# A change to a kernel

A Trainium2 kernel in Tile. Each change is traced through the code before it is run; then its result is given, and at the end why.

## The inputs

From the reference program:

~~~python
kernel_name = 'mk_seq_postln_d2_jaxref_r4_2a3e0e'
~~~

The reference program's inputs, by name, type and shape:

~~~text
L0_attn_x: float32 [8, 512, 256]
L0_attn_Wq: float32 [256, 256]
L0_attn_Wk: float32 [256, 256]
L0_attn_Wv: float32 [256, 256]
L0_attn_Wo: float32 [256, 256]
L0_ffn_w_red: float32 [256, 16]
L0_ffn_wg: float32 [8, 16]
L0_ffn_W1: float32 [8, 256, 512]
L0_ffn_b1: float32 [8, 512]
L0_ffn_W2: float32 [8, 512, 256]
L0_ffn_b2: float32 [8, 256]
L1_attn_qkv_w: float32 [256, 768]
L1_attn_qkv_b: float32 [768]
L1_attn_rq_w: float32 [256, 64]
L1_attn_rq_b: float32 [64]
L1_attn_rkv_w: float32 [256, 128]
L1_attn_rkv_b: float32 [128]
L1_attn_rout_w: float32 [64, 256]
L1_attn_rout_b: float32 [256]
L1_attn_out_w: float32 [256, 256]
L1_attn_out_b: float32 [256]
L1_attn_gl_w: float32 [16, 1]
L1_attn_gr_w: float32 [16, 1]
L1_ffn_ln_g: float32 [256]
L1_ffn_ln_b: float32 [256]
L1_ffn_bn_g: float32 [256]
L1_ffn_bn_b: float32 [256]
L1_ffn_bn_mean: float32 [256]
L1_ffn_bn_var: float32 [256]
L1_ffn_Wr: float32 [256, 8]
L1_ffn_br: float32 [8]
L1_ffn_W_down: float32 [8, 256, 64]
L1_ffn_b_down: float32 [8, 64]
L1_ffn_W_up: float32 [8, 64, 256]
L1_ffn_b_up: float32 [8, 256]
~~~

## The kernel

This version passes the check below. Parts that the changes do not touch are left out, as marked.

~~~python
from contextlib import ExitStack
import numpy as np
import concourse.bass as bass
import concourse.tile as tile
from concourse import mybir
from concourse.masks import make_identity
from concourse._compat import with_exitstack
F32 = mybir.dt.float32
BF16 = mybir.dt.bfloat16
I32 = mybir.dt.int32
AF = mybir.ActivationFunctionType
ALU = mybir.AluOpType
AX = mybir.AxisListType
PSUM = bass.MemoryType.PSUM
P = 128
S = 512
NT = S // P
D = 256
NC = D // P
HD = 16
E = 8
HID = 512
NHC = HID // P
B = 8
T = B * S
NSLOT = T // P + E - 1
LD = 64
NLAT = 64
LH = 4
FH = 64
EPS = 1e-5
BIG = 1.0e30
QSCALE = 0.25
SHIFT = 40.0
ORDERED = {
# ... lines 36 to 38 left out
SHARE0 = 1.1
SHARE1 = 1.9
@with_exitstack
def postln_d2_kernel(ctx: ExitStack, tc: tile.TileContext, a, out):
# ... lines 43 to 45 left out
    const = ctx.enter_context(tc.tile_pool(name="const", bufs=1))
    wts = ctx.enter_context(tc.tile_pool(name="wts", bufs=1))
    tok = ctx.enter_context(tc.tile_pool(name="tok", bufs=4))
    feat = ctx.enter_context(tc.tile_pool(name="feat", bufs=4))
    tmp = ctx.enter_context(tc.tile_pool(name="tmp", bufs=4))
    ppool = ctx.enter_context(tc.tile_pool(name="ppool", bufs=4))
    qkp = ctx.enter_context(tc.tile_pool(name="qkp", bufs=3))
    evp = ctx.enter_context(tc.tile_pool(name="evp", bufs=2))
    junkp = ctx.enter_context(tc.tile_pool(name="junkp", bufs=1))
    dram = ctx.enter_context(tc.tile_pool(name="dram", bufs=2, space=bass.MemoryType.DRAM))
    small = ctx.enter_context(tc.tile_pool(name="small", bufs=2))
    ps_a = ctx.enter_context(tc.tile_pool(name="ps_a", bufs=5, space=PSUM))
    ps_v = ctx.enter_context(tc.tile_pool(name="ps_v", bufs=1, space=PSUM))
    ps_f = ctx.enter_context(tc.tile_pool(name="ps_f", bufs=2, space=PSUM))
    def bank_a():
        return ps_a.tile([P, S], F32, tag="a", name="bank_a")
    def bank_v():
        return ps_v.tile([P, S], F32, tag="v", name="bank_v")
    def bank_f():
        return ps_f.tile([P, S], F32, tag="f", name="bank_f")
    def load(shape, src, name, eng=None, pool=wts):
        t = pool.tile(shape, F32, tag=name, name=name)
        (eng or nc.sync).dma_start(t, src)
        return t
    def rows(ap):
        return ap.rearrange("(c p) n -> p c n", p=P)
    def column(ap):
        return ap.rearrange("(c p) -> p c", p=P)
    def spread(ap, n):
        return ap.unsqueeze(0).to_broadcast([P, n])
    def tokens(ap):
        return ap.rearrange("(t p) d -> p t d", p=P)
    ident = const.tile([P, P], F32, tag="ident", name="ident")
    make_identity(nc, ident)
    def load_x(b):
        t = tok.tile([P, NT, D], F32, tag="k", name="x_sb")
        nc.sync.dma_start(t, tokens(a["x"][b]))
        return t
    x_next = load_x(0)
    wqkv0 = wts.tile([P, NC, 3 * D], F32, tag="wqkv", name="wqkv0")
# ... lines 86 to 109 left out
    neghalf = const.tile([P, 1], F32, tag="neghalf", name="neghalf")
    nc.gpsimd.memset(neghalf, -0.5)
    vps = []
    for i in range(2):
        vp = const.tile([P, NT, D // HD, 2 * HD], F32, tag=f"vp{i}", name=f"vp{i}")
        nc.gpsimd.memset(vp, 1.0)
        vps.append(vp)
    mxs = []
    for g in range(2):
        mx = const.tile([P, NT, 4, 2 * HD], F32, tag=f"mx{g}", name=f"mx{g}")
# ... lines 120 to 122 left out
    zero = const.tile([32, 64], F32, tag="zero", name="zero")
    nc.gpsimd.memset(zero, 0.0)
    den_d, rec_d = [], []
    for i in range(2):
        den_d.append(dram.tile([2, 4, S], F32, tag=f"den{i}", name=f"den{i}", bufs=1))
        rec = dram.tile([2, 4, 2, S], F32, tag=f"rec{i}", name=f"rec{i}", bufs=1)
        for par in range(2):
# ... lines 130 to 133 left out
    ones = const.tile([P, P], F32, tag="ones", name="ones")
    nc.gpsimd.memset(ones, 1.0)
    oh = const.tile([P, B, NT, E], F32, tag="oh", name="oh")
    score = const.tile([P, B, NT], F32, tag="score", name="score")
    place = const.tile([P, B, NT], F32, tag="place", name="place")
    run = const.tile([P, E], F32, tag="run", name="run")
    nc.vector.tensor_copy(run, iotae)
    ys = dram.tile([NSLOT * P, D], F32, tag="ys", name="ys", bufs=1)
    x1d = dram.tile([T + 1, D], F32, tag="x1d", name="x1d", bufs=1)
    nc.sync.dma_start(x1d[T:, :].rearrange("r (h k) -> (r h) k", k=64), zero[0:4, :])
    order = dram.tile([E * T, 1], F32, tag="order", name="order", bufs=1)
    free = tmp.tile([P, S], F32, tag="t", name="free")
    nc.gpsimd.memset(free, float(T))
    nc.sync.dma_start(order.rearrange("(p k) u -> p (k u)", p=P), free[:, 0 : E * T // P])
    def rsqrt_eps(dst, src, n):
        nc.gpsimd.tensor_scalar(dst, src, EPS, 1.0, ALU.add, ALU.mult)
        nc.gpsimd.tensor_tensor(dst, dst, neghalf.to_broadcast([P, n]), ALU.pow)
    wgsq = small.tile([E, HD], F32, tag="wgsq", name="wgsq")
    nc.vector.tensor_tensor(wgsq, wg, wg, ALU.mult)
    wgn = small.tile([E, 1], F32, tag="wgn", name="wgn")
    nc.vector.tensor_reduce(wgn, wgsq, AX.X, ALU.add)
    half = small.tile([E, 1], F32, tag="half", name="half")
# ... lines 156 to 162 left out
    wgT = const.tile([HD, E], F32, tag="wgT", name="wgT")
    nc.vector.tensor_copy(wgT, wgps[0:HD, 0:E])
    waiting = []
    queue = []
    debt = [0.0]
    turn = [0]
    def later(units, fn):
        waiting.append([units, fn])
    def step(gen):
        try:
            debt[0] -= next(gen)
            return True
        except StopIteration:
            queue.remove(gen)
            return False
    def other(share):
        for w in list(waiting):
            w[0] -= 1
            if w[0] <= 0:
                waiting.remove(w)
                w[1]()
        debt[0] = min(debt[0] + share, 2.0 * share)
        while queue and debt[0] > 0:
            turn[0] ^= 1
            step(queue[turn[0] % min(2, len(queue))])
    def finish(gen):
        while gen in queue:
            step(gen)
    def drain():
        while waiting or queue:
            while waiting:
                waiting.pop(0)[1]()
            if queue:
                step(queue[0])
        debt[0] = 0.0
    def to_features(src, dst):
        for c in range(NC):
            pt = bank_f()
            for t in range(NT):
                nc.tensor.transpose(
                    pt[:, t * P : (t + 1) * P], src[:, t, c * P : (c + 1) * P], ident
                )
            nc.scalar.copy(dst[:, c, :], pt)
            yield 0.8
    def project_T(dst_ps, w, col, xT, m=P):
        for kc in range(NC):
            nc.tensor.matmul(
                dst_ps, w[:, kc, col : col + m], xT[:, kc, :],
                start=(kc == 0), stop=(kc == NC - 1),
            )
    def layernorm(dst, src):
        mv = small.tile([P, NT, 2], F32, tag="mv", name="mv")
        for t in range(NT):
            st = small.tile([P, 6], F32, tag="st", name="st", bufs=4)
            nc.vector.bn_stats(st, src[:, t, :])
            nc.vector.bn_aggr(mv[:, t, :], st)
            if t == 1:
                yield 0.4
        rs = small.tile([P, NT], F32, tag="rs", name="rs")
        rsqrt_eps(rs, mv[:, :, 1], NT)
        nm = small.tile([P, NT], F32, tag="nm", name="nm")
        nc.gpsimd.tensor_tensor(nm, mv[:, :, 0], rs, ALU.mult)
        nc.gpsimd.tensor_scalar(nm, nm, -1.0, 1.0, ALU.mult, ALU.mult)
        yield 0.5
        for t in range(NT):
            nc.scalar.activation(
                dst[:, t, :], src[:, t, :], AF.Identity, bias=nm[:, t : t + 1],
                scale=rs[:, t : t + 1],
            )
            if t % 2 == 1:
                yield 0.4
    def values(vp, w, col, xT, bias):
        for tt in range(NT // 2):
            ps = bank_f()
            for i in range(2):
                t = 2 * tt + i
                for kc in range(NC):
                    nc.tensor.matmul(
                        ps[:, i * D : (i + 1) * D], xT[:, kc, t * P : (t + 1) * P],
                        w[:, kc, col : col + D], start=(kc == 0), stop=(kc == NC - 1),
                    )
            sv = ps.rearrange("p (t g u d) -> p t g u d", t=2, u=2, d=HD)
            dv = vp[:, 2 * tt : 2 * tt + 2].rearrange("p t (g u) d -> p t g u d", u=2)
            for u in range(2):
                dst, src = dv[:, :, :, u, u * HD : (u + 1) * HD], sv[:, :, :, u, :]
                if bias is None:
                    nc.scalar.copy(dst, src)
                else:
                    bv = bias.rearrange("p (g u d) -> p g u d", u=2, d=HD)[:, :, u, :]
                    nc.vector.tensor_tensor(
                        dst, src, bv.unsqueeze(1).to_broadcast([P, 2, D // HD // 2, HD]), ALU.add
                    )
            yield 1.8
    def scores_max(lay, seq, g, unit, u):
        c, par = g // 2, g % 2
        qk, mx = seq["qk"][c], mxs[par]
        col = HD * (1 - par)
        banks = [bank_a() for _ in range(2)]
        at = 0
        for qt in unit:
            k0, nk = lay["keys"][qt]
            for j in range(2):
                st = slice(64 * u + 32 * j, 64 * u + 32 * j + 32)
                nc.tensor.matmul(
                    banks[j][:, at : at + nk], qk[st, 0, par, qt * P : (qt + 1) * P],
                    qk[st, 1, par, k0 : k0 + nk], start=True, stop=True, skip_group_check=True,
                )
            at += nk
        at = 0
        for qt in unit:
            nk = lay["keys"][qt][1]
            for j in range(2):
                junk = junkp.tile([P, S], F32, tag="junk", name="junk")
                nc.vector.tensor_tensor_reduce(
                    out=junk[:, 0:nk], in0=banks[j][:, at : at + nk], in1=lay["mask"](nk),
                    scale=1.0, scalar=-3.0e38, op0=ALU.add, op1=ALU.max,
                    accum_out=mx[:, qt, 2 * u + j, col : col + 1],
                )
            at += nk
    def take_max(seq, g):
        c, par = g // 2, g % 2
        mt = bank_f()
        for qt in range(NT):
            nc.tensor.transpose(
                mt[:, qt * P : (qt + 1) * P], mxs[par][:, qt].rearrange("p s r -> p (s r)"), ident
            )
        q = seq["qk"][c][:, 0, par, :]
        nc.vector.scalar_tensor_tensor(q, mt, -1.0, q, ALU.mult, ALU.add)
    def weights(lay, seq, g, unit):
        c, par = g // 2, g % 2
        qk = seq["qk"][c]
        banks = [bank_a() for _ in range(4)]
        at = 0
        for kt in unit:
            q0, nq = lay["queries"][kt]
            for s in range(4):
                st = slice(32 * s, 32 * s + 32)
                nc.tensor.matmul(
                    banks[s][:, at : at + nq], qk[st, 1, par, kt * P : (kt + 1) * P],
                    qk[st, 0, par, q0 : q0 + nq], start=True, stop=True, skip_group_check=True,
                )
            at += nq
        pts = [ppool.tile([P, 2, S], F32, tag="p", name="pT") for _ in range(2)]
        for s in range(4):
            nc.scalar.activation(pts[s // 2][:, s % 2, 0:at], banks[s][:, 0:at], AF.Exp)
        for pT in pts:
            for view, pattern, base, ck in lay["select"](unit, pT):
                nc.gpsimd.affine_select(
                    view, view, pattern, ALU.is_ge, 0.0, base=base, channel_multiplier=ck
                )
        return pts
    def weighted(lay, seq, g, unit, pts, av):
        c, par = g // 2, g % 2
        at = 0
        for kt in unit:
            q0, nq = lay["queries"][kt]
            for s in range(4):
                nc.tensor.matmul(
                    av[32 * s : 32 * s + 32, q0 : q0 + nq],
                    seq["vp"][:, kt, 8 * c + 2 * s + par, :], pts[s // 2][:, s % 2, at : at + nq],
                    start=(kt == 0), stop=(kt == lay["last"]), skip_group_check=True,
                )
            at += nq
    def normalise(seq, c, ev):
        den, rec = den_d[c], rec_d[c]
        for par in range(2):
            nc.sync.dma_start(den[par], ev[16 * (1 - par) :: 32, par, :])
        dn = small.tile([64, 64], F32, tag="dn", name="dn")
        nc.sync.dma_start(dn, den.rearrange("p s (h k) -> (p s h) k", k=64))
        parts = []
        def reciprocals():
            rc = evp.tile([P, 2, S], F32, tag="rc", name="rc", bufs=1)
            parts.append(rc)
            nc.vector.tensor_scalar(dn, dn, 1e-30, None, ALU.max)
            nc.vector.reciprocal(dn, dn)
            for par in range(2):
                nc.sync.dma_start(
                    rec[par, :, par, :].rearrange("s (h k) -> s h k", k=64),
                    dn[32 * par : 32 * par + 32, :],
                )
                nc.sync.dma_start(
                    rc[:, par, :],
                    rec[par].rearrange("s z q -> (s z) q").unsqueeze(1).to_broadcast([8, 16, S]),
                )
            later(4, product)
        def product():
            rc = parts[0]
            nc.gpsimd.tensor_tensor(ev[:, 0, :], ev[:, 0, :], rc[:, 0, :], ALU.mult)
            nc.vector.tensor_tensor(ev[:, 1, :], ev[:, 1, :], rc[:, 1, :], ALU.mult)
            later(1, total)
        def total():
            nc.vector.tensor_tensor(seq["oT"][:, c, :], ev[:, 0, :], ev[:, 1, :], ALU.add)
            seq["done"] += 1
        later(5, reciprocals)
    def attention(lay, seqs, prepare, conclude, share):
        groups = [(b, g) for b in range(nb) for g in range(4)]
        def begin(b):
            seqs[b] = {"done": 0}
            gen = prepare(b, seqs[b])
            queue.append(gen)
            return gen
        nu = len(lay["k_units"])
        steps = [(n, k) for n in range(len(groups)) for k in range(nu)]
        ready = {0: begin(0)}
        def maxima(i):
            n, k = steps[i]
            b, g = groups[n]
            finish(ready[b])
            for u in range(2):
                scores_max(lay, seqs[b], g, lay["q_units"][k], u)
                yield
        late = []
        def products():
            seq, g, unit, pts, av = late.pop()
            weighted(lay, seq, g, unit, pts, av)
            if unit is not lay["k_units"][-1]:
                return
            if g % 2 == 0:
                seq["ev"] = evp.tile([P, 2, S], F32, tag="ev", name="ev")
            nc.scalar.copy(seq["ev"][:, g % 2, :], av)
            if g % 2 == 1:
                normalise(seq, g // 2, seq["ev"])
        for i in range(nu + 1):
            for _ in maxima(i):
                pass
        take_max(seqs[0], 0)
        for i, (n, k) in enumerate(steps):
            b, g = groups[n]
            seq = seqs[b]
            if k == 0 and g == 0:
                if b + 1 < nb:
                    ready[b + 1] = begin(b + 1)
                if b > 0:
                    queue.append(conclude(b - 1, seqs[b - 1]))
                seq["oT"] = feat.tile([P, NC, S], F32, tag="f", name="oT")
            unit = lay["k_units"][k]
            pts = weights(lay, seq, g, unit)
            other(share)
            ahead = maxima(i + nu + 1) if i + nu + 1 < len(steps) else iter(())
            next(ahead, None)
            if late:
                products()
            next(ahead, None)
            if k == 0:
                av = bank_v()
            late.append((seq, g, unit, pts, av))
            other(share)
            if k == nu - 1 and n + 1 < len(groups):
                take_max(seqs[groups[n + 1][0]], groups[n + 1][1])
            if lay["third"]:
                other(share)
        products()
        drain()
        queue.append(conclude(nb - 1, seqs[nb - 1]))
        drain()
    def project_residual(oT, w, x):
# ... lines 419 to 430 left out
    def first_argmax(dl, oh, n):
        eq = small.tile([P, n, E], F32, tag="eq", name="eq")
        nc.vector.tensor_scalar(eq, dl, 0.0, None, ALU.is_equal)
        io = iota8.unsqueeze(1).to_broadcast([P, n, E])
        nc.vector.tensor_tensor(eq, eq, io, ALU.mult)
        mn = small.tile([P, n], F32, tag="mn", name="mn")
        nc.vector.tensor_reduce(mn, eq, AX.X, ALU.min)
        if oh is not None:
            nc.vector.tensor_tensor(oh, io, mn.unsqueeze(2).to_broadcast([P, n, E]), ALU.is_equal)
        return mn
    def indirect(out, out_index, in_, in_index):
        return nc.gpsimd.indirect_dma_start(
            out=out, in_=in_,
            out_offset=out_index if out_index is None else bass.IndirectOffsetOnAxis(ap=out_index, axis=0),
            in_offset=in_index if in_index is None else bass.IndirectOffsetOnAxis(ap=in_index, axis=0),
        )
    lay0 = {
        "last": 2, "third": False, "mask": lambda nk: maskc[:, S - nk :],
        "keys": [(0, (qt + 1) * P) for qt in range(NT)],
        "queries": [(kt * P, S - kt * P) for kt in range(NT)],
        "q_units": [(3,), (2, 0), (1,)], "k_units": [(0,), (1, 3), (2,)],
        "select": lambda unit, pT: [
            (pT[:, :, at : at + P], [[0, 2], [1, P]], 0, -1)
            for at in ((0, S - P) if len(unit) > 1 else (0,))
        ],
    }
    def layer0_prepare(b, seq):
        nonlocal x_next
        seq["x"] = x = x_next
        if b + 1 < nb:
            x_next = load_x(b + 1)
        xT = feat.tile([P, NC, S], F32, tag="f", name="xT")
        yield from to_features(x, xT)
        seq["qk"] = []
        for c in range(NC):
            qk = qkp.tile([P, 2, 2, S], F32, tag="qk", name="qk")
            seq["qk"].append(qk)
            for j, (w, scale) in enumerate(((wq0, QSCALE), (wk0, 1.0))):
                ps = bank_f()
                project_T(ps, w, c * P, xT)
                raw = tmp.tile([P, S], F32, tag="t", name="raw")
                nc.scalar.activation(raw, ps, AF.Copy, scale=scale)
                rc = tmp.tile([P, S], F32, tag="t", name="rcos")
                nc.gpsimd.tensor_tensor(rc, raw, cos, ALU.mult)
                yield 1.8
                rp = bank_f()
                nc.tensor.matmul(rp, rot, raw, start=True, stop=True)
                rs = tmp.tile([P, S], F32, tag="t", name="rsin")
                nc.vector.tensor_tensor(rs, rp, sin, ALU.mult)
                yield 0.9
                nc.vector.tensor_tensor(rs, rs, rc, ALU.add)
                for par in range(2):
                    if j == 0:
                        nc.gpsimd.tensor_scalar(
                            qk[:, j, par, :], rs, pm[:, par : par + 1], 1.0, ALU.mult, ALU.mult
                        )
                    else:
                        nc.gpsimd.tensor_scalar(
                            qk[:, j, par, :], rs, pm[:, par : par + 1], pm[:, 2 + par : 3 + par],
                            ALU.mult, ALU.add,
                        )
# ... lines 492 to 494 left out
    def layer0_conclude(b, seq):
        x1 = seq["x"]
        while seq["done"] < NC:
            yield SHARE0
        yield from project_residual(seq["oT"], wo0, x1)
        yield from layernorm(x1, x1)
        nc.sync.dma_start(tokens(x1d[b * S : (b + 1) * S, :]), x1)
        xT = feat.tile([P, NC, S], F32, tag="f", name="x1T")
        yield from to_features(x1, xT)
        xr = bank_f()
        project_T(xr[0:HD, :], wred, 0, xT, HD)
        xr_sb = tmp.tile([P, S], F32, tag="t", name="xr_sb")
        nc.scalar.copy(xr_sb[0:HD, :], xr[0:HD, :])
        yield 1.8
        lg = bank_f()
        for t in range(NT):
            nc.tensor.matmul(
                lg[:, t * E : (t + 1) * E], xr_sb[0:HD, t * P : (t + 1) * P], wgT,
                start=True, stop=True,
            )
        lgv = lg[:, 0 : NT * E].rearrange("p (t e) -> p t e", e=E)
        mx = small.tile([P, NT], F32, tag="lmx", name="lmx")
        nc.vector.tensor_reduce(mx, lgv, AX.X, ALU.max)
        dl = small.tile([P, NT, E], F32, tag="dl", name="dl")
        nc.vector.tensor_tensor(dl, lgv, mx.unsqueeze(2).to_broadcast([P, NT, E]), ALU.subtract)
        ex = small.tile([P, NT, E], F32, tag="ex", name="ex")
        nc.scalar.activation(ex, dl, AF.Exp)
        first_argmax(dl, oh[:, b], NT)
        yield 0.8
        den = small.tile([P, NT], F32, tag="rden", name="rden")
# ... lines 525 to 527 left out
        rk = bank_f()
        nc.tensor.matmul(rk[:, 0 : NT * E], tri, ohf, start=True, stop=False, skip_group_check=True)
        for t in range(1, NT):
            nc.tensor.matmul(
                rk[:, t * E : NT * E], ones, ohf[:, 0 : (NT - t) * E], start=False,
                stop=(t == NT - 1), skip_group_check=True,
            )
        tot = rk[:, NT * E : 2 * NT * E]
        nc.tensor.matmul(tot, ones, ohf, start=True, stop=True, skip_group_check=True)
        rank = small.tile([P, NT, E], F32, tag="rank", name="rank")
        nc.vector.tensor_tensor(
# ... lines 539 to 543 left out
        pi = small.tile([P, NT], I32, tag="pi", name="pi")
        for t in range(NT):
            nc.gpsimd.tensor_copy(pi[:, t : t + 1], place[:, b, t : t + 1])
            ins = indirect(order, pi[:, t : t + 1], tid[:, b * NT + t : b * NT + t + 1], None).ins
            tc.declare_no_dep(ins, group="order", reason="no two tokens have the same place")
            tc.add_to_no_dep_group("order", ins)
        more = small.tile([P, E], F32, tag="more", name="more")
# ... lines 551 to 553 left out
    def layer0_slots(w1, w2):
        def one(shape, name, dt=F32):
            return const.tile(shape, dt, tag=name, name=name)
        def over(ap, n):
            return ap.unsqueeze(1).to_broadcast([P, n, E])
        b2b = qkp.tile([P, 2, 2, S], F32, tag="qk", name="b2b").rearrange("p a b (u d) -> p (a b u) d", d=D)
        nc.sync.dma_start(b2b, a["b2"].unsqueeze(0).to_broadcast([P, E, D]))
        cnt = one([P, E], "cnt")
        nc.vector.tensor_tensor(cnt, run, iotae, ALU.subtract)
        big = ppool.tile([P, 2, S], F32, tag="p", name="big")
# ... lines 564 to 588 left out
        listed = ppool.tile([P, 2, S], F32, tag="p", name="listed")
        indirect(listed[:, 0, 0:P], None, order.rearrange("(r k) u -> r (k u)", k=P), rowi)
        diag = tmp.tile([P, S], F32, tag="t", name="diag")
# ... lines 592 to 601 left out
        def fetch(j):
            xgs[j] = tmp.tile([P, S], F32, tag="t", name="xg")
            indirect(xgs[j][:, 0:D], None, x1d, ri[:, j : j + 1])
# ... lines 605 to 617 left out
        def gathered(j):
            pt = bank_v()
            for c in range(NC):
                nc.tensor.transpose(
                    pt[:, c * P : (c + 1) * P], xgs[j][:, c * P : (c + 1) * P], ident
                )
            nc.scalar.copy(xgs[j][:, D:S], pt[:, 0:D])
        def hidden(j):
            ps = pss[j] = [bank_a(), bank_a()]
            for kc in range(NC):
                nc.tensor.matmul(
                    ps[0], xgs[j][:, D + kc * P : D + (kc + 1) * P],
                    w1[:, bass.ds(es[j], 1), kc, :].rearrange("p e h -> p (e h)"),
                    start=(kc == 0), stop=(kc == NC - 1),
                )
            hgs[j] = ppool.tile([P, 2, S], F32, tag="p", name="hg")
            nc.vector.tensor_copy(hgs[j][:, 0, :], ps[0])
        def activated(j):
            h, g, ps = hgs[j][:, 0, :], hgs[j][:, 1, :], pss[j]
            for hc in range(NHC):
                nc.tensor.transpose(ps[1][:, hc * P : (hc + 1) * P], h[:, hc * P : (hc + 1) * P], ident)
            for hc in range(NHC):
                nc.scalar.activation(
                    g[:, hc * P : (hc + 1) * P], ps[1][:, hc * P : (hc + 1) * P], AF.Gelu,
                    bias=b1j[:, j, hc : hc + 1],
                )
        def outputs(j):
# ... lines 645 to 652 left out
            y = tok.tile([P, NT, D], F32, tag="k", name="yj")[:, 0, :]
# ... lines 654 to 658 left out
        def expert(j):
            es[j] = nc.values_load(
                ei[0:1, j : j + 1],
                engines=[mybir.EngineType.PE, mybir.EngineType.DVE],
                min_val=0, max_val=E - 1,
            )
# ... lines 665 to 686 left out
        nc.vector.tensor_tensor(yi, shs, place.rearrange("p b t -> p (b t)"), ALU.add)
        return yi
    with tc.tile_pool(name="experts", bufs=1) as experts:
        w1 = experts.tile([P, E, NC, HID], F32, tag="w1", name="w1")
        w2 = experts.tile([P, NHC, E, D], F32, tag="w2", name="w2")
        for e in range(E):
            nc.sync.dma_start(w1[:, e], rows(a["W1"][e]))
            nc.scalar.dma_start(w2[:, :, e, :], rows(a["W2"][e]))
        with tc.manual_schedule(engines=ORDERED):
            attention(lay0, {}, layer0_prepare, layer0_conclude, SHARE0)
            wqkv = load([P, NC, 3 * D], rows(a["qkv_w"]), "wqkv")
            wo1 = load([P, NC, D], rows(a["out_w"]), "wo")
            yi = layer0_slots(w1, w2)
    w1p = ctx.enter_context(tc.tile_pool(name="w1p", bufs=1))
    tok1 = ctx.enter_context(tc.tile_pool(name="tok1", bufs=5))
    zt1 = ctx.enter_context(tc.tile_pool(name="zt1", bufs=2))
    rem1 = ctx.enter_context(tc.tile_pool(name="rem1", bufs=3))
    def load1(shape, src, name):
        return load(shape, src, name, pool=w1p)
    bqk = load1([P, 4], column(a["qkv_b"][0 : 2 * D]), "bqk")
    bvb = load1([P, D], spread(a["qkv_b"][2 * D : 3 * D], D), "bvb")
# ... lines 708 to 722 left out
    glr = w1p.tile([P, 2], F32, tag="glr", name="glr")
    for h in range(P // HD):
        nc.sync.dma_start(glr[h * HD : (h + 1) * HD, 0:1], a["gl_w"])
        nc.sync.dma_start(glr[h * HD : (h + 1) * HD, 1:2], a["gr_w"])
    lng = load1([P, NC], column(a["ln_g"]), "lng")
    lnb = load1([P, NC], column(a["ln_b"]), "lnb")
# ... lines 729 to 735 left out
    qsc = w1p.tile([P, 2], F32, tag="qsc", name="qsc")
    nc.vector.tensor_scalar(qsc, pm[:, 0:2], QSCALE, None, ALU.mult)
    qkb = w1p.tile([P, 2, NC, 2], F32, tag="qkb", name="qkb")
# ... lines 739 to 744 left out
    gl = w1p.tile([P, P], F32, tag="gl", name="gl")
    gr = w1p.tile([P, P], F32, tag="gr", name="gr")
    nc.vector.tensor_scalar(gl, hblk, glr[:, 0:1], None, ALU.mult)
    nc.vector.tensor_scalar(gr, hblk, glr[:, 1:2], None, ALU.mult)
    bna = w1p.tile([P, NC], F32, tag="bna", name="bna")
    rsqrt_eps(bna, bnv, NC)
    nc.vector.tensor_tensor(bna, bna, bng, ALU.mult)
    def window(unit, pT):
        v = pT.rearrange("p j (a w k) -> p j a w k", w=2, k=P)
        n = sum(kt < NT - 1 for kt in unit)
        return [
            (v[:, :, :, 0, :], [[0, 2], [0, 2], [1, P]], -1, -1),
            (v[:, :, 0:n, 1, :], [[0, 2], [0, n], [-P, P]], -1, P + 1),
        ]
    lay1 = {
        "last": NT - 1, "third": True, "mask": lambda nk: maskw if nk > P else maskw0,
        "keys": [(0, P)] + [((qt - 1) * P, 2 * P) for qt in range(1, NT)],
        "queries": [(kt * P, 2 * P) for kt in range(NT - 1)] + [((NT - 1) * P, P)],
        "q_units": [(1, 2), (3, 0)], "k_units": [(0, 1), (2, 3)],
        "select": window,
    }
    def latent(xT, seq):
        pool = small.tile([P, NC, 2, NLAT], F32, tag="pool", name="pool", bufs=1)
        nc.vector.tensor_reduce(
            pool[:, :, 0, :], xT.rearrange("p c (l k) -> p c l k", k=S // NLAT), AX.X, ALU.add
        )
        nc.gpsimd.tensor_copy(pool[:, :, 1, :], pool[:, :, 0, :])
        ps = bank_f()
        project_T(ps[0:LD, :], rqw, 0, xT, LD)
        rq = tmp.tile([P, S], F32, tag="t", name="rq")
        nc.scalar.activation(rq[0:LD, :], ps[0:LD, :], AF.Identity, bias=rqb, scale=QSCALE)
        yield 1.8
        ps = bank_f()
# ... lines 778 to 782 left out
        for kc in range(NC):
            nc.tensor.matmul(
                ps[:, P : P + LD], pool[:, kc].rearrange("p u l -> p (u l)"),
                rkvw[:, kc, LD : 2 * LD], start=(kc == 0), stop=(kc == NC - 1),
                skip_group_check=True,
            )
        rk = small.tile([LD, NLAT], F32, tag="rk", name="rk", bufs=1)
        nc.scalar.activation(rk, ps[0:LD, 0:NLAT], AF.Identity, bias=rkb, scale=NLAT / S)
        rv = small.tile([P, LD], F32, tag="rv", name="rv", bufs=1)
        nc.vector.scalar_tensor_tensor(rv, ps[:, P : P + LD], NLAT / S, rvb, ALU.mult, ALU.add)
        kbd = small.tile([LD, LH, NLAT], F32, tag="kbd", name="kbd", bufs=1)
# ... lines 794 to 797 left out
        rvbd = small.tile([P, 2, LD], F32, tag="rvbd", name="rvbd", bufs=1)
# ... lines 799 to 803 left out
        for tt in range(NT // 2):
            sc = bank_f()
            for i in range(2):
                t = 2 * tt + i
                nc.tensor.matmul(
                    sc[:, i * D : (i + 1) * D], rq[0:LD, t * P : (t + 1) * P],
                    kbd.rearrange("p h l -> p (h l)"), start=True, stop=True,
                )
            pl = tmp.tile([P, S], F32, tag="t", name="pl")
            pls.append(pl)
            p4 = pl.rearrange("p (t h l) -> p t h l", t=2, h=LH)
            for i in range(2):
# ... lines 816 to 820 left out
            mx = small.tile([P, 2 * LH], F32, tag="mx", name="lat_mx", bufs=2)
            p8 = pl.rearrange("p (h l) -> p h l", l=NLAT)
            nc.vector.tensor_reduce(mx, p8, AX.X, ALU.max)
            nc.vector.tensor_tensor(
                p8, p8, mx.unsqueeze(2).to_broadcast([P, 2 * LH, NLAT]), ALU.subtract
            )
            nc.scalar.activation(pl, pl, AF.Exp)
            yield 0.1
            den = small.tile([P, 2 * LH], F32, tag="den", name="lat_den", bufs=2)
            nc.vector.tensor_reduce(den, p8, AX.X, ALU.add)
            nc.vector.reciprocal(den, den)
            if tt == 0:
                nc.vector.tensor_scalar(den[:, 0:LH], den[:, 0:LH], rowm[:, 1:2], None, ALU.mult)
            nc.gpsimd.tensor_tensor(
                p8, p8, den.unsqueeze(2).to_broadcast([P, 2 * LH, NLAT]), ALU.mult
            )
            yield 0.1
        plT = rem1.tile([P, 2, S], F32, tag="plT", name="plT", bufs=1)
# ... lines 839 to 852 left out
        lat = tmp.tile([P, S], F32, tag="t", name="lat")
        nc.scalar.copy(lat[0:LD, :], ps[0:LD, :])
        yield 1.8
        rem = seq["rem"] = rem1.tile([P, NC, S], F32, tag="rem", name="rem")
        for c in range(NC):
            ps = bank_f()
            nc.tensor.matmul(
                ps, routw[:, c * P : (c + 1) * P], lat[0:LD, :], start=True, stop=True
            )
            nc.scalar.activation(rem[:, c, :], ps, AF.Identity, bias=routb[:, c : c + 1])
            yield 0.9
    fetched = {}
    def layer1_fetch(b):
        x2 = tok1.tile([P, NT, D], F32, tag="k1", name="x2")
        nc.sync.dma_start(x2, tokens(x1d[b * S : (b + 1) * S, :]))
        yg = tok.tile([P, NT, D], F32, tag="k", name="yg")
        for t in range(NT):
            indirect(yg[:, t, :], None, ys, yi[:, b * NT + t : b * NT + t + 1])
        return x2, yg
    def layer1_prepare(b, seq):
        if b == 0:
            fetched[0] = layer1_fetch(0)
        x2, yg = fetched.pop(b)
        seq["x"] = x2
        if b == 0:
# ... lines 878 to 884 left out
        yield 0.2
        xT = feat.tile([P, NC, S], F32, tag="f", name="x2T")
        yield from to_features(x2, xT)
        nc.gpsimd.tensor_tensor(x2, x2, ob.unsqueeze(1).to_broadcast([P, NT, D]), ALU.add)
        seq["qk"] = []
        for c in range(NC):
            qk = qkp.tile([P, 2, 2, S], F32, tag="qk", name="qk")
            seq["qk"].append(qk)
            for j, scale in enumerate((qsc, pm)):
                ps = bank_f()
                project_T(ps, wqkv, j * D + c * P, xT)
                for par in range(2):
                    nc.scalar.activation(
                        qk[:, j, par, :], ps, AF.Identity,
                        bias=qkb[:, j, c, par : par + 1], scale=scale[:, par : par + 1],
                    )
                yield 1.8
# ... lines 902 to 906 left out
    def layer1_conclude(b, seq):
        oT, rem, x3 = seq["oT"], seq["rem"], seq["x"]
        while seq["done"] < NC:
            yield SHARE1
        for c in range(NC):
            z = bank_f()
            nc.tensor.matmul(z, gl, oT[:, c, :], start=True, stop=False)
            nc.tensor.matmul(z, gr, rem[:, c, :], start=False, stop=True)
            g = tmp.tile([P, S], F32, tag="t", name="g")
            nc.scalar.activation(g, z, AF.Tanh, scale=0.5)
            nc.gpsimd.tensor_tensor(oT[:, c, :], oT[:, c, :], rem[:, c, :], ALU.subtract)
            yield 1.8
            nc.vector.tensor_scalar(g, g, 0.5, 0.5, ALU.mult, ALU.add)
            nc.vector.tensor_tensor(oT[:, c, :], oT[:, c, :], g, ALU.mult)
            nc.gpsimd.tensor_tensor(oT[:, c, :], oT[:, c, :], rem[:, c, :], ALU.add)
            yield 0.1
        yield from project_residual(oT, wo1, x3)
        yield from layernorm(x3, x3)
        zn = tok.tile([P, NT, D], F32, tag="k", name="zn")
        yield from layernorm(zn, x3)
        zT = zt1.tile([P, NC, S], F32, tag="z", name="zT")
        zs = small.tile([P, NC], F32, tag="zs", name="zs")
        for c in range(NC):
# ... lines 930 to 934 left out
            nc.scalar.activation(
                zT[:, c, :], pt, AF.Identity, bias=lnb[:, c : c + 1], scale=lng[:, c : c + 1],
                accum_out=zs[:, c : c + 1],
            )
            yield 0.8
# ... lines 940 to 942 left out
        zb = tmp.tile([P, S], F32, tag="t", name="zb")
# ... lines 944 to 953 left out
        l1 = small.tile([P, E], F32, tag="l1", name="l1")
        nc.vector.tensor_tensor(l1, lg[:, 0:E], br, ALU.add)
        yield 0.4
        mx = small.tile([P, 1], F32, tag="l1mx", name="l1mx")
        nc.vector.tensor_reduce(mx, l1, AX.X, ALU.max)
        nc.vector.tensor_scalar(l1, l1, mx, None, ALU.subtract)
        ie = first_argmax(l1.unsqueeze(1), None, 1)
        fi = small.tile([P, 4], F32, tag="fi", name="fi")
# ... lines 962 to 965 left out
        ii = small.tile([P, 4], I32, tag="ii", name="ii")
        nc.vector.tensor_copy(ii, fi)
        wd = small.tile([P, NC, FH], F32, tag="wd", name="wd", bufs=1)
        for kc in range(NC):
            indirect(wd[:, kc, :], None, wdown, ii[:, kc : kc + 1])
        bd = small.tile([FH, 1], F32, tag="bd", name="bd", bufs=1)
        indirect(bd, None, bdown, ii[0:FH, 2:3])
        wu = small.tile([FH, D], F32, tag="wu", name="wu", bufs=1)
        indirect(wu, None, wup, ii[0:FH, 2:3])
        bu = small.tile([P, D], F32, tag="bu", name="bu", bufs=1)
        indirect(bu, None, bup, ii[:, 3:4])
        ex = small.tile([P, E], F32, tag="l1ex", name="l1ex")
        gate = small.tile([P, 1], F32, tag="gate", name="gate")
        nc.scalar.activation(ex, l1, AF.Exp, accum_out=gate)
        nc.vector.reciprocal(gate, gate)
        yield 0.5
        later(4, lambda: queue.append(layer1_expert(b, x3, zn, zT, wd, bd, wu, bu, gate)))
    def layer1_expert(b, x3, y, zT, wd, bd, wu, bu, gate):
        ps = bank_f()
        project_T(ps[0:FH, :], wd, 0, zT, FH)
        hT = tmp.tile([P, S], F32, tag="t", name="hT")
        nc.scalar.activation(hT[0:FH, :], ps[0:FH, :], AF.Relu, bias=bd)
        yield 1.8
        for tt in range(NT // 2):
            ps = bank_f()
            for i in range(2):
                t = 2 * tt + i
                nc.tensor.matmul(
                    ps[:, i * D : (i + 1) * D], hT[0:FH, t * P : (t + 1) * P], wu,
                    start=True, stop=True,
                )
            yt = y[:, 2 * tt : 2 * tt + 2, :]
# ... lines 998 to 1005 left out
            )
            yield 1.0
        yield from layernorm(y, y)
        nc.sync.dma_start(tokens(out[b]), y)
        yield 0.1
    with tc.manual_schedule(engines=ORDERED):
        attention(lay1, {}, layer1_prepare, layer1_conclude, SHARE1)
def _constants():
    f = np.float32
    inv = (1.0 / np.power(f(10000.0), np.arange(0, HD, 2, dtype=f) / f(HD))).astype(f)
    ang = np.arange(S, dtype=f)[:, None] * inv[None, :]
    ang = np.tile(np.repeat(ang, 2, axis=1), (1, P // HD)).T
    rot = np.zeros((P, P), f)
    for i in range(0, P, 2):
        rot[i + 1, i] = -1.0
        rot[i, i + 1] = 1.0
    p = np.arange(P)
    maskc = np.zeros((P, S), f)
    maskc[:, S - P :] = np.where(p[None, :] > p[:, None], -BIG, 0.0)
    maskw = np.zeros((P, 2 * P), f)
    maskw[:, :P] = np.where((p[None, :] >= p[:, None]) & (p[None, :] >= 1), 0.0, -BIG)
    maskw[:, P:] = np.where(p[None, :] < p[:, None], 0.0, -BIG)
    maskw0 = maskw[:, P:].copy()
    maskw0[0, 0] = 0.0
    odd = p % 32 >= HD
    one = np.stack([(p % 32) // 2 == HD // 2, p % 32 < 2], axis=1).astype(f)
    pm = np.concatenate([np.stack([~odd, odd], axis=1).astype(f), one], axis=1)
    pos = np.arange(NT)[None, :] * P + p[:, None]
    maskl = np.where(np.arange(NLAT)[None, None, :] < (pos // (S // NLAT))[:, :, None], 0.0, -BIG)
    rowm = np.stack([p >= 1, p >= S // NLAT], axis=1)
    rvblk = np.zeros((P, 2, LD), f)
    for i in range(2):
        for u in range(2):
            h = 2 * i + u
            rvblk[u * NLAT : (u + 1) * NLAT, i, h * HD : (h + 1) * HD] = 1.0
    c = {
        "c_cos": np.cos(ang), "c_sin": np.sin(ang), "c_rot": rot,
        "c_pm": pm, "c_maskw0": maskw0,
        "c_maskc": maskc, "c_maskw": maskw, "c_maskl": maskl, "c_rowm": rowm,
        "c_latblk": np.arange(LD)[:, None] // HD == np.arange(LH)[None, :],
        "c_rvblk": rvblk,
        "c_hblk": p[:, None] // HD == p[None, :] // HD,
        "c_iota8": np.broadcast_to(np.arange(E) - E, (P, E)),
        "c_iotap": p[:, None],
        "c_tri": p[:, None] < p[None, :],
        "c_iotae": np.broadcast_to(np.arange(E) * T, (P, E)),
        "c_iotam": np.broadcast_to(np.arange(T // P) * P, (P, T // P)),
        "c_cum": np.broadcast_to(np.arange(E)[None, :] <= np.arange(E)[:, None], (P, E, E)),
        "c_tid": p[:, None] + np.arange(B * NT)[None, :] * P,
    }
    return {k: np.ascontiguousarray(v, dtype=f) for k, v in c.items()}
_NAMES = {
    "x": "L0_attn_x", "w_red": "L0_ffn_w_red", "wg": "L0_ffn_wg", "W1": "L0_ffn_W1",
# ... lines 1059 to 1068 left out
_TRANSPOSED = {
    "wqT": "L0_attn_Wq", "wkT": "L0_attn_Wk", "wvT": "L0_attn_Wv", "woT": "L0_attn_Wo",
}
def kernel(**inputs):
# ... lines 1073 to 1082 left out
    for k, v in arrays.items():
        feed[f"in_{k}"] = v
        aps[k] = nc.dram_tensor(f"in_{k}", v.shape, mybir.dt.from_np(v.dtype), kind="ExternalInput").ap()
    out = nc.dram_tensor("out_0", arrays["x"].shape, F32, kind="ExternalOutput").ap()
    with tile.TileContext(nc) as tc:
        postln_d2_kernel(tc, aps, out)
    r = _run(nc, [feed], core_ids=[0])
    return r.results[0]["out_0"]
~~~

## The check

Each version is built for the chip and then run in the instruction-level simulator with its race detector on. The run must end, and the outputs must be finite and agree with the reference within bounds. A version can fail by a data race, a semaphore race, a deadlock, NaN or inf, wrong values, a read of memory that it has not written, or a refusal by the build. The simulator fills memory that was never written with NaN and refuses most reads of bytes that still belong to an earlier tile. Tile gives a tile its slot at its first write; tiles of one tag take their slots in the order in which the code first writes them, while other ready work may be reordered; a deadlock over slots is found when the kernel is built.

## Change 1, to the kernel above

~~~diff
--- before.py
+++ after.py
@@ -253,32 +253,58 @@
                         dst, src, bv.unsqueeze(1).to_broadcast([P, 2, D // HD // 2, HD]), ALU.add
                     )
             yield 1.8
-    def scores_max(lay, seq, g, unit, u):
-        c, par = g // 2, g % 2
-        qk, mx = seq["qk"][c], mxs[par]
-        col = HD * (1 - par)
-        banks = [bank_a() for _ in range(2)]
-        at = 0
-        for qt in unit:
-            k0, nk = lay["keys"][qt]
-            for j in range(2):
-                st = slice(64 * u + 32 * j, 64 * u + 32 * j + 32)
-                nc.tensor.matmul(
-                    banks[j][:, at : at + nk], qk[st, 0, par, qt * P : (qt + 1) * P],
-                    qk[st, 1, par, k0 : k0 + nk], start=True, stop=True, skip_group_check=True,
-                )
-            at += nk
-        at = 0
-        for qt in unit:
-            nk = lay["keys"][qt][1]
-            for j in range(2):
-                junk = junkp.tile([P, S], F32, tag="junk", name="junk")
-                nc.vector.tensor_tensor_reduce(
-                    out=junk[:, 0:nk], in0=banks[j][:, at : at + nk], in1=lay["mask"](nk),
-                    scale=1.0, scalar=-3.0e38, op0=ALU.add, op1=ALU.max,
-                    accum_out=mx[:, qt, 2 * u + j, col : col + 1],
-                )
-            at += nk
+    def scores(lay, top, low, u):
+        products, banks = [], []
+        for side, work in enumerate((top, low)):
+            if work is None:
+                continue
+            seq, g, unit = work
+            qk, par = seq["qk"][g // 2], g % 2
+            pair = u if side == 0 else 1 - u
+            mine = [bank_a() for _ in range(2)]
+            banks.append(mine)
+            at = 0
+            for i, t in enumerate(unit):
+                x0, nx = lay["keys" if side == 0 else "queries"][t]
+                for j in range(2):
+                    st = slice(64 * pair + 32 * j, 64 * pair + 32 * j + 32)
+                    products.append((
+                        i, mine[j][:, at : at + nx], qk[st, side, par, t * P : (t + 1) * P],
+                        qk[st, 1 - side, par, x0 : x0 + nx],
+                    ))
+                at += nx
+        for i in range(2):
+            for part, dst, lhsT, rhs in products:
+                if part == i:
+                    nc.tensor.matmul(dst, lhsT, rhs, start=True, stop=True, skip_group_check=True)
+        if top is not None:
+            seq, g, unit = top
+            mx, col = mxs[g % 2], HD * (1 - g % 2)
+            mine = banks.pop(0)
+            at = 0
+            for qt in unit:
+                nk = lay["keys"][qt][1]
+                for j in range(2):
+                    junk = junkp.tile([P, S], F32, tag="junk", name="junk")
+                    nc.vector.tensor_tensor_reduce(
+                        out=junk[:, 0:nk], in0=mine[j][:, at : at + nk], in1=lay["mask"](nk),
+                        scale=1.0, scalar=-3.0e38, op0=ALU.add, op1=ALU.max,
+                        accum_out=mx[:, qt, 2 * u + j, col : col + 1],
+                    )
+                at += nk
+        if low is None:
+            return None
+        seq, g, unit = low
+        mine = banks.pop(0)
+        n = sum(lay["queries"][kt][1] for kt in unit)
+        pT = ppool.tile([P, 2, S], F32, tag="p", name="pT")
+        for j in range(2):
+            nc.scalar.activation(pT[:, j, 0:n], mine[j][:, 0:n], AF.Exp)
+        for view, pattern, base, ck in lay["select"](unit, pT):
+            nc.gpsimd.affine_select(
+                view, view, pattern, ALU.is_ge, 0.0, base=base, channel_multiplier=ck
+            )
+        return pT
     def take_max(seq, g):
         c, par = g // 2, g % 2
         mt = bank_f()
@@ -288,29 +314,6 @@
             )
         q = seq["qk"][c][:, 0, par, :]
         nc.vector.scalar_tensor_tensor(q, mt, -1.0, q, ALU.mult, ALU.add)
-    def weights(lay, seq, g, unit):
-        c, par = g // 2, g % 2
-        qk = seq["qk"][c]
-        banks = [bank_a() for _ in range(4)]
-        at = 0
-        for kt in unit:
-            q0, nq = lay["queries"][kt]
-            for s in range(4):
-                st = slice(32 * s, 32 * s + 32)
-                nc.tensor.matmul(
-                    banks[s][:, at : at + nq], qk[st, 1, par, kt * P : (kt + 1) * P],
-                    qk[st, 0, par, q0 : q0 + nq], start=True, stop=True, skip_group_check=True,
-                )
-            at += nq
-        pts = [ppool.tile([P, 2, S], F32, tag="p", name="pT") for _ in range(2)]
-        for s in range(4):
-            nc.scalar.activation(pts[s // 2][:, s % 2, 0:at], banks[s][:, 0:at], AF.Exp)
-        for pT in pts:
-            for view, pattern, base, ck in lay["select"](unit, pT):
-                nc.gpsimd.affine_select(
-                    view, view, pattern, ALU.is_ge, 0.0, base=base, channel_multiplier=ck
-                )
-        return pts
     def weighted(lay, seq, g, unit, pts, av):
         c, par = g // 2, g % 2
         at = 0
@@ -357,7 +360,7 @@
     def attention(lay, seqs, prepare, conclude, share):
         groups = [(b, g) for b in range(nb) for g in range(4)]
         def begin(b):
-            seqs[b] = {"done": 0}
+            seqs[b] = {"done": 0, "group": 0}
             gen = prepare(b, seqs[b])
             queue.append(gen)
             return gen
@@ -365,12 +368,12 @@
         steps = [(n, k) for n in range(len(groups)) for k in range(nu)]
         ready = {0: begin(0)}
         def maxima(i):
+            if i >= len(steps):
+                return None
             n, k = steps[i]
             b, g = groups[n]
             finish(ready[b])
-            for u in range(2):
-                scores_max(lay, seqs[b], g, lay["q_units"][k], u)
-                yield
+            return seqs[b], g, lay["q_units"][k]
         late = []
         def products():
             seq, g, unit, pts, av = late.pop()
@@ -383,8 +386,8 @@
             if g % 2 == 1:
                 normalise(seq, g // 2, seq["ev"])
         for i in range(nu + 1):
-            for _ in maxima(i):
-                pass
+            for u in range(2):
+                scores(lay, maxima(i), None, u)
         take_max(seqs[0], 0)
         for i, (n, k) in enumerate(steps):
             b, g = groups[n]
@@ -395,14 +398,15 @@
                 if b > 0:
                     queue.append(conclude(b - 1, seqs[b - 1]))
                 seq["oT"] = feat.tile([P, NC, S], F32, tag="f", name="oT")
+            seq["group"] = g
             unit = lay["k_units"][k]
-            pts = weights(lay, seq, g, unit)
+            low = (seq, g, unit)
+            pts = [None, None]
+            pts[1] = scores(lay, maxima(i + nu + 1), low, 0)
             other(share)
-            ahead = maxima(i + nu + 1) if i + nu + 1 < len(steps) else iter(())
-            next(ahead, None)
             if late:
                 products()
-            next(ahead, None)
+            pts[0] = scores(lay, maxima(i + nu + 1), low, 1)
             if k == 0:
                 av = bank_v()
             late.append((seq, g, unit, pts, av))
@@ -444,6 +448,7 @@
             out_offset=out_index if out_index is None else bass.IndirectOffsetOnAxis(ap=out_index, axis=0),
             in_offset=in_index if in_index is None else bass.IndirectOffsetOnAxis(ap=in_index, axis=0),
         )
+    seqs0, seqs1 = {}, {}
     lay0 = {
         "last": 2, "third": False, "mask": lambda nk: maskc[:, S - nk :],
         "keys": [(0, (qt + 1) * P) for qt in range(NT)],
@@ -463,6 +468,8 @@
         yield from to_features(x, xT)
         seq["qk"] = []
         for c in range(NC):
+            while c > 0 and b > 0 and seqs0[b - 1]["group"] < 2:
+                yield SHARE0
             qk = qkp.tile([P, 2, 2, S], F32, tag="qk", name="qk")
             seq["qk"].append(qk)
             for j, (w, scale) in enumerate(((wq0, QSCALE), (wk0, 1.0))):
@@ -693,7 +700,7 @@
             nc.sync.dma_start(w1[:, e], rows(a["W1"][e]))
             nc.scalar.dma_start(w2[:, :, e, :], rows(a["W2"][e]))
         with tc.manual_schedule(engines=ORDERED):
-            attention(lay0, {}, layer0_prepare, layer0_conclude, SHARE0)
+            attention(lay0, seqs0, layer0_prepare, layer0_conclude, SHARE0)
             wqkv = load([P, NC, 3 * D], rows(a["qkv_w"]), "wqkv")
             wo1 = load([P, NC, D], rows(a["out_w"]), "wo")
             yi = layer0_slots(w1, w2)
@@ -888,6 +895,8 @@
         nc.gpsimd.tensor_tensor(x2, x2, ob.unsqueeze(1).to_broadcast([P, NT, D]), ALU.add)
         seq["qk"] = []
         for c in range(NC):
+            while c > 0 and b > 0 and seqs1[b - 1]["group"] < 2:
+                yield SHARE1
             qk = qkp.tile([P, 2, 2, S], F32, tag="qk", name="qk")
             seq["qk"].append(qk)
             for j, scale in enumerate((qsc, pm)):
@@ -1009,7 +1018,7 @@
         nc.sync.dma_start(tokens(out[b]), y)
         yield 0.1
     with tc.manual_schedule(engines=ORDERED):
-        attention(lay1, {}, layer1_prepare, layer1_conclude, SHARE1)
+        attention(lay1, seqs1, layer1_prepare, layer1_conclude, SHARE1)
 def _constants():
     f = np.float32
     inv = (1.0 / np.power(f(10000.0), np.arange(0, HD, 2, dtype=f) / f(HD))).astype(f)
~~~

### Trace

1. The hunks in order.
   - `scores_max` becomes `scores(lay, top, low, u)`, which also does the weights' products for one pair of strips. It takes tag "a" banks, "junk", and one "p" tile per call.
   - `weights` goes.
   - `begin` adds `"group": 0`.
   - `maxima` returns a tuple or None and is no longer a generator.
   - The preamble calls `scores(..., None, u)`.
   - The main loop sets `seq["group"] = g` and fills `pts[1]`, then `pts[0]`.
   - `seqs0, seqs1` are created and passed to `attention`.
   - Both prepares get a spin before the second "qk" tile.

2. Operands of `scores`. For the top, side = 0: lhsT is `qk[st, 0, par, t*P...]` and rhs is `qk[st, 1, par, x0...]`, the old maxima product. For the low, side = 1: lhsT is `qk[st, 1, ...]`, rhs `qk[st, 0, ...]` with `lay["queries"]`, the old weights product. `pair = u if side == 0 else 1 - u`: u=0 gives the low strips 64 and 96, stored in `pts[1]`; u=1 gives 0 and 32, stored in `pts[0]`. `weighted` reads `pts[s // 2][:, s % 2]`, so s=2,3 come from pair 1. The indices agree.

3. Is every product issued? `for i in range(2)` covers units of at most two entries. In lay0 the units are (3,), (2,0), (1,) and (0,), (1,3), (2,); in lay1 all hold two. Widths: (2,0) gives 384+128 = 512; (1,3) gives 384+128 = 512; lay1's (0,1) gives 256+256, and (2,3) gives 256+128. All fit the 512 columns of one bank.

4. Row tiles and banks. The Trainium skill's PSUM page says two TensorE writes from different row tiles of one tiling mode into one bank × quadrant collide. Could the interleaved order do that? Each `mine[j]` takes only strip `64*pair + 32*j`, so one bank sees one row tile, and live tiles have different banks. A later tile in the same slot must wait for the release after its DVE or ACT reader. `start=True` on the second part clears the bits of the first but leaves its data; nothing accumulates on either. This suspicion ends there.

5. Bank slots. One call holds four of five tag "a" banks. Creation order is top 0, 1, low 0, 1, and part 0 writes in the same order. The next call needs four: one free, three released by the reduces and exps of the previous call, all earlier in program order. No consumer of a call's bank is issued after a later call.

6. "p" slots. At step i, `pts[1]` is written while the two tiles of step i-1 await `products()`: three live. Then `products()` reads them, and `pts[0]` follows. At most three of four are needed. Both entries are filled before `late.append`, so `weighted` never meets None.

7. Maxima against `take_max`. With nu=3, step i issues the top of step i+4. The last unit of group n+1 has index 3n+5, issued at i = 3n+1; `take_max(n+1)` is issued at 3n+2. With nu=2 the last is 2n+3, issued at i = 2n, before 2n+1. At the step of `take_max(n+1)` the top is already group n+2, k=0. It writes `mxs` of the parity of n, whose `take_max(n)` transposes were issued one group earlier, so Tile orders the overwrite. Group n+2 always has the other c, or the next sequence, so its q is not yet shifted. The preamble covers i = 0..nu before `take_max(seqs[0], 0)`.

8. Can the new spin hang the build? `finish` is `while gen in queue: step(gen)`, which never advances `group`. In layer 0, `finish(ready[b+1])` is first reached at i+4 = 12(b+1), so i = 12b+8, which is g=2, k=2. In layer 1, i+3 = 8(b+1) gives i = 8b+5, which is g=2, k=1. `seq["group"] = g` stands before `scores(lay, maxima(...), ...)` and has been 2 since the group's k=0. The condition `< 2` is therefore false. Inside `other`, each spin subtracts SHARE0 or SHARE1, positive, so `debt[0] > 0` ends. Sequence 0 is exempt through `b > 0`.

9. The "qk" slots: three. Tile (b+1, 1) replaces (b, 0), read by groups 0 and 1. The last such read is the low call u=1 at g=1, k=nu-1, issued before `group` becomes 2. So the guard puts the new tile after every reader. Tile (b+1, 0) replaces (b-1, 1), whose last low product precedes `begin(b+1)`. Both waits point backwards.

10. `maxima` is now evaluated before the low products, so the rest of a prepare is issued before them. Does it destroy what they read? At i = 12b+8 the low reads (b, 1), while the prepare writes (b+1, 1) in the slot of (b, 0). Which values tile the prepare writes is in left-out lines of layer0_prepare and layer1_prepare and is not judged.

11. Pacing. The spin uses up budget, chiefly in layer 1. There prepare reaches the guard after about 0.1+1.7+0.2+1.6+3.6 = 7.2 units, and the guard opens at call 12. `finish` then drives `debt` negative and holds conclude(b-1) back. Could a held slot then be wanted by an earlier instruction? "f": oT(b-1), oT(b), oT(b+1) and xT(b+2) are four of four when conclude(b-1) lags. "rem" has three; conclude(b-1) uses its tile at its start, long before rem(b+2).

12. A tight place is `wd`, bufs=1: the expert of b-1 must be issued near or before the end of conclude(b). In a middle trip expert(b-1) enters the first two places once the prepare has been finished, and alternates with conclude(b). Its read of `wd` is its first action. In the last sequence no prepare competes, about 45 units of budget, so the backlog shrinks before `drain`. The layer1_conclude and layer1_expert lines left out prevent an exact count; the margin is estimated, not proved.

13. Other x tiles: load x(b+3) may wait in the sync queue for the transposes of x(b-1). Those transposes need no later sync DMA once the `x1d` store has been issued, which layernorm's end does early in conclude. The exact unit count depends on project_residual, partly left out.

14. New names: `seqs0` and `seqs1` are bound before either prepare runs, and `begin` fills them with `group`. `seqs0[b - 1]` exists for b > 0. The exps read PSUM on ScalarE, and the selects are on SBUF by GpSimd, legal both.

15. Weighing: indices, banks and order all close. The riskiest new access is the write of the second "qk" tile over (b, 0), closed by `seqs0[b - 1]["group"] < 2` and its twin. What remains is a slot deadlock from the altered pacing, possible but not shown. The forecast is a pass.

Verdict before the run: it passes the check (chance of passing: 79 in 100).

### Result

The version passed the check. It also gave the right result on a Trainium2 chip.

## Why change 1 passed

A near version deadlocked:

~~~text
DeadlockException: Deadlock detected!
Tile x2_11234 (needed by I-11235, InstDMACopy from kernel.py::870) is waiting for a slot of tag 'k1' of pool 'tok1' (bufs=5); all of that tag's slots are held by x2_10267, x2_8163, x2_8255, x2_8817, x2_9526.
Tile qk_10124 (needed by I-10128, InstActivation from kernel.py::900) is waiting for a slot of tag 'qk' (without tag= or offset=, a tile's tag is its name) of pool 'qkp' (bufs=3); all of that tag's slots are held by qk_10038, qk_9442, qk_9501.
Tile bank_f_10166 (needed by I-10167, InstMatmult from kernel.py::935) is waiting for a slot of tag 'f' of pool 'ps_f' (bufs=2); all of that tag's slots are held by bank_f_10125, bank_f_10132.
[cut]
~~~

From that version to this one:

~~~diff
--- before.py
+++ after.py
@@ -361,5 +361,5 @@
         groups = [(b, g) for b in range(nb) for g in range(4)]
         def begin(b):
-            seqs[b] = {"done": 0}
+            seqs[b] = {"done": 0, "group": 0}
             gen = prepare(b, seqs[b])
             queue.append(gen)
@@ -399,4 +399,5 @@
                     queue.append(conclude(b - 1, seqs[b - 1]))
                 seq["oT"] = feat.tile([P, NC, S], F32, tag="f", name="oT")
+            seq["group"] = g
             unit = lay["k_units"][k]
             low = (seq, g, unit)
@@ -448,4 +449,5 @@
             in_offset=in_index if in_index is None else bass.IndirectOffsetOnAxis(ap=in_index, axis=0),
         )
+    seqs0, seqs1 = {}, {}
     lay0 = {
         "last": 2, "third": False, "mask": lambda nk: maskc[:, S - nk :],
@@ -467,4 +469,6 @@
         seq["qk"] = []
         for c in range(NC):
+            while c > 0 and b > 0 and seqs0[b - 1]["group"] < 2:
+                yield SHARE0
             qk = qkp.tile([P, 2, 2, S], F32, tag="qk", name="qk")
             seq["qk"].append(qk)
@@ -697,5 +701,5 @@
             nc.scalar.dma_start(w2[:, :, e, :], rows(a["W2"][e]))
         with tc.manual_schedule(engines=ORDERED):
-            attention(lay0, {}, layer0_prepare, layer0_conclude, SHARE0)
+            attention(lay0, seqs0, layer0_prepare, layer0_conclude, SHARE0)
             wqkv = load([P, NC, 3 * D], rows(a["qkv_w"]), "wqkv")
             wo1 = load([P, NC, D], rows(a["out_w"]), "wo")
@@ -892,4 +896,6 @@
         seq["qk"] = []
         for c in range(NC):
+            while c > 0 and b > 0 and seqs1[b - 1]["group"] < 2:
+                yield SHARE1
             qk = qkp.tile([P, 2, 2, S], F32, tag="qk", name="qk")
             seq["qk"].append(qk)
@@ -1013,5 +1019,5 @@
         yield 0.1
     with tc.manual_schedule(engines=ORDERED):
-        attention(lay1, {}, layer1_prepare, layer1_conclude, SHARE1)
+        attention(lay1, seqs1, layer1_prepare, layer1_conclude, SHARE1)
 def _constants():
     f = np.float32
~~~

The easiest place to break is the write of the second "qk" tile of sequence b+1. Pool `qkp` has `bufs=3`, so that tile takes the slot of tile (b, 0), which groups 0 and 1 of sequence b read. The last reader is the low half of `scores(lay, maxima(i + nu + 1), low, 1)` at g=1, k=nu-1. It now stands after the step's first `other(share)`, and `other` advances the prepare.

`while c > 0 and b > 0 and seqs1[b - 1]["group"] < 2` keeps the tile back until `seq["group"] = g` has stored 2, after every reader is issued.

The near version lacks this line. In its message `qk_10124`, needed by the InstActivation I-10128, finds all three slots held. `bank_f_10125` and `bank_f_10132` are likely `ps` tiles waiting behind that activation, and I-10167 waits for a third bank of two. Likely the last readers stand behind these on in-order queues (`ORDERED` is left out). The `x2` tile shows layer 1; its wait is likely a consequence.

The message gives the rule: a slot wait whose holders cannot be released is a deadlock. In the earlier kernel `weights` issued all four strips before the step's first `other(share)`, so the last read came one `other` earlier. That pacing likely protected it.

The trace in hindsight. Steps 8 and 9 decided it: the spin ends before `finish` meets it, and the guard puts the new "qk" tile after the last read of (b, 0). Step 11's opening at call 12 (four steps of three calls) recounts correctly.

Step 1 is false in one detail: 'one "p" tile per call'. Preamble calls have `low` None and return before `ppool.tile`: 8 such calls in layer 0, 6 in layer 1.

The result settles the open doubts of steps 11 to 13 about slots of "f", "rem", `wd` and the x tiles: the build found no cycle. Step 10 and steps 12 and 13 rested partly on left-out lines; step 12's margin was an estimate.

To carry over. When a split moves some readers of a rotating tile past a point where a background generator advances, check that the generator cannot issue the write that reuses the slot before the last reader is issued, and that any guard for this opens before a forced finish reaches it.
